# A change to a kernel

A Trainium2 kernel in raw Bass. Each change is traced through the code before it is run; then its result is given, and at the end why.

## The inputs

The reference program's inputs, by name, type and shape:

~~~text
x: float32 [4, 512, 256]
ctx_1024: float32 [4, 1024, 256]
mask_BxSxS2_bf1: bool [4, 512, 1024]
L0_xattn_w_sim: float32 [768]
L0_xattn_b_sim: float32 [1]
L0_xattn_W_qv: float32 [1024, 256]
L0_xattn_b_qv: float32 [256]
L0_ffn_gate_w: float32 [12, 256]
L0_ffn_expert_bias: float32 [12]
L0_ffn_w1: float32 [8, 512, 256]
L0_ffn_w2: float32 [8, 256, 512]
L1_xattn_Wq: float32 [256, 256]
L1_xattn_Wkv: float32 [256, 512]
L1_xattn_Wo: float32 [256, 256]
L1_ffn_Wg: float32 [256, 8]
L1_ffn_alpha: float32 [8]
L1_ffn_ln_w: float32 [8, 256]
L1_ffn_ln_b: float32 [8, 256]
L1_ffn_fc1_w: float32 [8, 256, 1024]
L1_ffn_fc1_b: float32 [8, 1024]
L1_ffn_fc2_w: float32 [8, 1024, 256]
L1_ffn_fc2_b: float32 [8, 256]
~~~

## The kernel

This version passes the check below. Parts that the changes do not touch are left out, as marked.

~~~python
from collections import namedtuple
from contextlib import ExitStack
import numpy as np
import concourse.bass as bass
from concourse import mybir
F32 = mybir.dt.float32
BF16 = mybir.dt.bfloat16
F32R = mybir.dt.float32r
I32 = mybir.dt.int32
U8 = mybir.dt.uint8
ALU = mybir.AluOpType
ACT = mybir.ActivationFunctionType
# ... lines 13 to 15 left out
B, S, D = 4, 512, 256
# ... lines 17 to 91 left out
def attention0(nc, m, dram):
    with ExitStack() as ctx:
# ... lines 94 to 148 left out
        with nc.Block() as block:
# ... lines 150 to 184 left out
            def _(pe):
# ... lines 186 to 196 left out
                def scores(b, t):
                    q = b % 2
                    if t == 0:
                        pe.wait_ge(s["u_lo"], b * KD + KD)
                        pe.wait_ge(s["raw_lo"], b * 4 + 2)
                    if b or t == LAST:
                        pe.wait_ge(s["exp_done"], b * TB + t if b else 1)
                    elif t == 2:
                        pe.wait_ge(s["enc_t_ready"], KD)
                    ts = slice(t * P, (t + 1) * P)
                    for half in range(2):
                        hs = slice(half * 512, (half + 1) * 512)
                        mm = three_passes([(u_hi[q][:, k, ts], u_lo[q][:, k, ts], ct_hi[q][:, k, hs], ct_lo[q][:, k, hs])
                                           for k in range(KD)], bank(b, t)[:, hs], True, True)
                    mm.then_inc(s["qk_done"], 1)
                def turn(g):
                    pe.wait_ge(s["prob_ready"], g + 1)
                    for half, done in enumerate(("tp_lo", "tp_hi")):
                        if g:
                            pe.wait_ge(s["pt_lo"], g * 2 + half - 1)
                        for j in range(JC // 2):
                            at = half * 512 + j * P
                            mm = nc.tensor.transpose(tp[half][:, j * P:(j + 1) * P], prob[g % 2][:, at:at + P], ident)
                        mm.then_inc(s[done], 1)
                def values(b, pair, part):
                    q = b % 2
                    pe.wait_ge(s["pt_lo"], (b * TB + pair * 2 + 2) * 2)
                    if pair == 0 and part == 0:
                        pe.wait_ge(s["raw_lo"], b * 4 + 4)
                        if b:
                            pe.wait_ge(s["hq_a"], b)
                            pe.wait_ge(s["hq_d"], b)
                    ts = slice(pair * 2 * P, (pair + 1) * 2 * P)
                    js = range(part * (JC // 2), (part + 1) * (JC // 2))
                    for k in range(KD):
                        ks = slice(k * P, (k + 1) * P)
                        mm = three_passes([(cn_hi[q][:, j, ks], cn_lo[q][:, j, ks], pt_hi[:, j, ts], pt_lo[:, j, ts])
                                           for j in js], av[:, k * S + ts.start:k * S + ts.stop], part == 0, part == 1)
                    if pair and part:
                        mm.then_inc(s["av_done"], 1)
# ... lines 237 to 286 left out
                scores(0, 0)
                scores(0, 1)
                scores(0, 2)
                turn(0)
                scores(0, 3)
# ... lines 292 to 296 left out
                values(0, 0, 0)
                for b in range(1, B + 1):
                    p, now, more = b - 1, b < B, b < B - 1
                    if now:
                        scores(b, 0)
# ... lines 302 to 311 left out
                    values(p, 0, 1)
                    if now:
                        scores(b, 1)
# ... lines 315 to 317 left out
                    values(p, 1, 0)
                    if now:
                        scores(b, 2)
                        turn(b * TB + 1)
                    weighted_rows(p)
                    values(p, 1, 1)
                    if now:
                        scores(b, 3)
                        turn(b * TB + 2)
                        values(b, 0, 0)
# ... lines 328 to 610 left out
def attention1(nc, m, dram, e):
    with ExitStack() as ctx:
# ... lines 613 to 644 left out
        xb = ps("xb", [P, S])
        av = ps("av", [P, S])
        ident = m.const[:, C_IDENT:C_IDENT + P]
        names = ("wo_in y0_in0 y0_in1 y1_in y2_in y3_in x_sum sum_p sum_d1 sum_d2 sum_d3 x_bn stat sqrt_done ctx_in0 ctx_in1 ctx_in2 ctx_in3 mask_in mfin_ready minf_ready ctx_hi ctx_lo xn_ready xn_tp "
                 "xn_hi xn_lo q_done q_hi q_lo k_done k_hi k_lo v_done v_in qk_done max_done exp_done inv_done prob_ready "
                 "tp_lo tp_hi pt_act pt_dve av_done att_ready proj_done x_ready").split()
# ... lines 651 to 729 left out
        def gpsimd(pool):
# ... lines 731 to 742 left out
            def add_experts(b, k):
                part = (b - 1) * 2 + k
# ... lines 745 to 753 left out
                pool.wait_ge(s["sum_p"], (part + 1) * TB)
                if k:
                    pool.wait_ge(s[f"sum_d{b}"], 16)
                nc.gpsimd.dma_start(m.x[:, b * TB:(b + 1) * TB, :], scaled[k], accum_op=ALU.add).then_inc(s[f"sum_d{b}"], 16)
            pool.wait_ge(s["xn_ready"], TB)
            for k in range(2):
                add_experts(1, k)
            for b in range(B):
                for u in range(UP):
                    normal(b, u)
                    if b == 0 and u < 2:
                        add_experts(2, u)
                    if b == 0 and 1 <= u <= 2:
                        add_experts(3, u - 1)
                    if b < B - 1:
                        if u in (3, 5):
                            ctx_low(b + 1, u - 3)
                            ctx_low(b + 1, u - 2)
                        if u >= TB:
                            mask_tile(pool, b + 1, u - TB)
        def tensor(pe):
            def three_passes(out, parts):
                pairs = [p for part in parts for p in three(*part)]
                for n, (lhs, rhs) in enumerate(pairs):
                    mm = nc.tensor.matmul(out, lhs, rhs, start=(n == 0), stop=(n == len(pairs) - 1))
                return mm
            def turn_x(k, bank):
                for t in range(TB):
                    mm = nc.tensor.transpose(bank[:, t * P:(t + 1) * P], xn[:, t, k * P:(k + 1) * P], ident)
                mm.then_inc(s["xn_tp"], 1)
            def k_proj(c, half, bank):
                cs = slice(c * P, (c + 1) * P)
                hs = slice(half * 512, (half + 1) * 512)
                three_passes(bank, [(wkv_hi[:, k, cs], wkv_lo[:, k, cs], ctx_hi[:, k, hs], ctx_lo[:, k, hs])
                                       for k in range(KD)]).then_inc(s["k_done"], 1)
            def q_proj(c, bank, ahead=False):
                cs = slice(c * P, (c + 1) * P)
                for k in range(KD):
                    if ahead:
                        pe.wait_ge(s["xn_lo"], k + 1)
                    pairs = three(wq_hi[:, k, cs], wq_lo[:, k, cs], xn_hi[:, k, :], xn_lo[:, k, :])
                    for n, (lhs, rhs) in enumerate(pairs):
                        mm = nc.tensor.matmul(bank, lhs, rhs, start=(k == 0 and n == 0), stop=(k == KD - 1 and n == 2))
                mm.then_inc(s["q_done"], 1)
            def v_proj(c, bank):
                for j in range(2):
                    js = slice((c * 2 + j) * P, (c * 2 + j + 1) * P)
                    mm = three_passes(bank[:, j * D:(j + 1) * D],
                                      [(ctx_hi[:, k, js], ctx_lo[:, k, js], wkv_hi[:, k, D:2 * D], wkv_lo[:, k, D:2 * D])
                                       for k in range(KD)])
                mm.then_inc(s["v_done"], 1)
            def scores(b, u):
                hp, t = divmod(u, TB)
                ts = slice(t * P, (t + 1) * P)
                if t == 0:
                    pe.wait_ge(s["k_lo"], (b * KD + hp) * 2 + 2)
                    pe.wait_ge(s["q_lo" if b or u else "q_hi"], b * KD + hp + 1)
                if b or u:
                    pe.wait_ge(s["max_done"], unit(b, u, 0))
                for half in range(2):
                    hs = slice(half * 512, (half + 1) * 512)
                    for n, (qx, kx) in enumerate(three(q_hi, q_lo, k_hi, k_lo)):
                        if b == 0 and u == 0 and n == 2:
                            pe.wait_ge(s["q_lo"], 1)
                        for side in range(2):
                            rows = slice(side * HD, (side + 1) * HD)
                            mm = nc.tensor.matmul(sc[side][:, hs], qx[rows, hp, ts], kx[rows, hp, hs],
                                                  start=(n == 0), stop=(n == 2))
                mm.then_inc(s["qk_done"], 1)
            def turn(b, u, side):
                n = unit(b, u, side)
                pe.wait_ge(s["prob_ready"], n + 1)
                for half, (done, kept) in enumerate((("tp_lo", "pt_act"), ("tp_hi", "pt_dve"))):
                    if n:
                        pe.wait_ge(s[kept], n)
                    for j in range(JC // 2):
                        at = half * 512 + j * P
                        mm = nc.tensor.transpose(tp[half][:, j * P:(j + 1) * P], prob[(2 * u + side) % 4][:, at:at + P], ident)
                    mm.then_inc(s[done], 1)
            def values(b, m, part):
# ... lines 834 to 839 stand in the diff
                    for side in range(2):
                        mm = nc.tensor.matmul(av[side * HD:(side + 1) * HD, pair_cols(pair)], v[:, j, hp * 2 + side, :],
                                              pt[side][:, j, pair_cols(pair)], start=(j == 0), stop=(j == JC - 1))
                if part:
                    mm.then_inc(s["av_done"], 1)
            def project(b, half, bank):
                for t in range(2):
                    for k in range(KD):
                        mm = nc.tensor.matmul(bank[:, t * D:(t + 1) * D], heads_out(b, k, half)[:, t * P:(t + 1) * P],
                                              wo[:, k, :], start=(k == 0), stop=(k == KD - 1))
                mm.then_inc(s["proj_done"], 1)
            pe.wait_ge(e["split_lo"], PARTS)
            pe.wait_ge(e["y_ready"], 2 + NB)
            k_proj(0, 0, xb[:])
            k_proj(0, 1, av[:])
            k_proj(1, 0, sc[0][:, 0:512])
            k_proj(1, 1, sc[0][:, 512:1024])
            v_proj(0, sc[1][:, 0:512])
            v_proj(1, sc[1][:, 512:1024])
            pe.wait_ge(s["k_lo"], 2)
            v_proj(2, av[:])
            v_proj(3, xb[:])
            for _ in range(17):
                nc.tensor.matmul(tp[0][:], ctx_hi[:, 0, 0:P], ctx_hi[:, 0, 0:S], start=True, stop=True)
            pe.wait_ge(s["xn_ready"], TB)
            for k in range(KD):
                turn_x(k, tp[k])
            pe.wait_ge(s["v_in"], 4)
# ... lines 868 to 895 stand in the diff
                    v_proj(0, xb[:])
                turn(b, 1, 0)
                if before:
                    pe.wait_ge(s["v_in"], b * 4 + 1)
# ... lines 900 to 926 stand in the diff
                        pe.wait_ge(s["x_ready"], b * 2)
# ... lines 928 to 963 stand in the diff
            pe.wait_ge(s["pt_dve"], B * UP * 2)
            project(B - 1, 1, tp[1])
        def scalar(act):
            def x_norm(b, t):
                act.wait_ge(s["stat"], 15)
                nc.scalar.activation(xn[:, t, :], m.x[:, ds(b * TB + t, 1), :].rearrange("p a d -> p (a d)"), ACT.Identity,
                                     scale=m.rstd[:, ds(b * TB + t, 1)], bias=m.nmr[:, ds(b * TB + t, 1)]).then_inc(s["xn_ready"], 1)
            def ctx_high(b, p):
                k, hs = ctx_piece(p)
                act.wait_ge(s[f"ctx_in{p}"], b * 16)
                act.wait_ge(s["v_in"], b * 4)
                nc.scalar.activation(ctx_hi[:, k, hs], ctx_raw(b, p), ACT.Copy).then_inc(s["ctx_hi"], 1)
            def x_high(b, k, bank):
                act.wait_ge(s["xn_tp"], b * KD + k + 1)
                nc.scalar.activation(xn_hi[:, k, :], bank[:], ACT.Copy).then_inc(s["xn_hi"], 1)
            def k_high(b, c, half, bank):
                act.wait_ge(s["k_done"], (b * KD + c) * 2 + half + 1)
                nc.scalar.activation(k_hi[:, c, half * 512:(half + 1) * 512], bank, ACT.Copy).then_inc(s["k_hi"], 1)
            def q_high(b, c, bank):
                act.wait_ge(s["q_done"], b * KD + c + 1)
                nc.scalar.activation(q_hi[:, c, :], bank[:], ACT.Copy, scale=SCALE).then_inc(s["q_hi"], 1)
            def keep_v(b, c, bank):
                act.wait_ge(s["v_done"], b * 4 + c + 1)
                nc.scalar.activation(v[:, 2 * c:2 * c + 2, :, :],
                                     bank.rearrange("p (j h d) -> p j h d", h=H, d=HD), ACT.Copy).then_inc(s["v_in"], 1)
            def exponentials(b, u, side):
                w = (2 * u + side) % 4
                act.wait_ge(s["max_done"], unit(b, u, side) + 1)
                nc.scalar.activation(prob[w][:], prob[w][:], ACT.Exp, scale=-1.0, bias=nmax[:, w:w + 1],
                                     accum_out=rsum[:, w:w + 1]).then_inc(s["exp_done"], 1)
            def keep_first(b, u, side):
                t = u % TB
                act.wait_ge(s["tp_lo"], unit(b, u, side) + 1)
                nc.scalar.activation(pt[side][:, 0:4, t * P:(t + 1) * P], tp[0][:].rearrange("p (j i) -> p j i", i=P),
                                     ACT.Copy).then_inc(s["pt_act"], 1)
            def keep_heads(b, m):
                hp, pair = divmod(m, 2)
                act.wait_ge(s["av_done"], b * 4 + m + 1)
                nc.scalar.activation(heads_out(b, hp, pair), av[:, pair_cols(pair)], ACT.Copy).then_inc(s["att_ready"], 1)
            def keep_and_exp(b, u):
                if u:
                    keep_first(b, u - 1, 0)
                elif b:
                    keep_first(b - 1, 7, 0)
                exponentials(b, u, 0)
                exponentials(b, u, 1)
            def root(b, more, steps):
                act.wait_ge(s["stat"], steps)
                nc.scalar.activation(m.std[:, cols(b, more)], m.var[:, cols(b, more)], ACT.Sqrt,
                                     bias=m.const[:, C_EPS:C_EPS + 1]).then_inc(s["sqrt_done"], 1)
            act.sem_inc(s["ctx_hi"], PIECES)
            k_high(0, 0, 0, xb[:])
            k_high(0, 0, 1, av[:])
            k_high(0, 1, 0, sc[0][:, 0:512])
            k_high(0, 1, 1, sc[0][:, 512:1024])
            keep_v(0, 0, sc[1][:, 0:512])
            keep_v(0, 1, sc[1][:, 512:1024])
            keep_v(0, 2, av[:])
            keep_v(0, 3, xb[:])
            root(0, 1, 6)
            for k in range(KD):
                x_high(0, k, tp[k])
            q_high(0, 0, xb)
            for b in range(B):
                before, more = b > 0, b < B - 1
                if before:
# ... lines 1030 to 1044 stand in the diff
                if before:
                    keep_v(b, 1, xb[:])
# ... lines 1047 to 1055 stand in the diff
                if more:
                    ctx_high(b + 1, 0)
                    ctx_high(b + 1, 1)
# ... lines 1059 to 1093 stand in the diff
        def vector(dve):
            def x_low(b, k, bank):
                dve.wait_ge(s["xn_hi"], b * KD + k + 1)
                nc.vector.tensor_tensor(xn_lo[:, k, :], bank[:], xn_hi[:, k, :], ALU.subtract).then_inc(s["xn_lo"], 1)
            def add_experts(n):
                half, k, t = n // TB, n // 2 % 2, n // TB * 2 + n % 2
                if n % TB == 0:
                    dve.wait_ge(s[f"y0_in{half}"], 32)
                if k:
                    dve.wait_ge(s["x_sum"], n - 1)
                nc.vector.scalar_tensor_tensor(m.x[:, t, :], y_of[0][k][:, t, :], m.g[:, k, t:t + 1], m.x[:, t, :],
                                               ALU.mult, ALU.add).then_inc(s["x_sum"], 1)
            def summed(b):
                if b:
                    dve.wait_ge(s[f"sum_d{b}"], 32)
                else:
                    dve.wait_ge(s["x_sum"], 2 * TB)
                batch_stats(nc, m, b).then_inc(s["x_bn"], 1)
            def k_low(b, c, half, bank):
                hs = slice(half * 512, (half + 1) * 512)
                dve.wait_ge(s["k_hi"], (b * KD + c) * 2 + half + 1)
                nc.vector.tensor_tensor(k_lo[:, c, hs], bank, k_hi[:, c, hs], ALU.subtract).then_inc(s["k_lo"], 1)
            def q_low(b, c, bank):
                dve.wait_ge(s["q_hi"], b * KD + c + 1)
                nc.vector.scalar_tensor_tensor(q_lo[:, c, :], bank[:], SCALE, q_hi[:, c, :],
                                               ALU.mult, ALU.subtract).then_inc(s["q_lo"], 1)
            def maximum(b, u, side):
                t, w = u % TB, (2 * u + side) % 4
                if side == 0:
                    dve.wait_ge(s["qk_done"], b * UP + u + 1)
                    dve.wait_ge(s["minf_ready"], b * TB + t + 1)
                apart(m, dve)
                nc.vector.tensor_tensor_reduce(out=prob[w][:], in0=sc[side][:], in1=minf[:, t, :], scale=-1.0,
                                               scalar=BIG, op0=ALU.add, op1=ALU.min,
                                               accum_out=nmax[:, w:w + 1]).then_inc(s["max_done"], 1)
            def invert(b, u, side):
                w = (2 * u + side) % 4
                dve.wait_ge(s["exp_done"], unit(b, u, side) + 1)
                nc.vector.reciprocal(rinv[:, w:w + 1], rsum[:, w:w + 1]).then_inc(s["inv_done"], 1)
            def keep_second(b, u, side):
                t = u % TB
                dve.wait_ge(s["tp_hi"], unit(b, u, side) + 1)
                nc.vector.tensor_copy(pt[side][:, 4:8, t * P:(t + 1) * P], tp[1][:].rearrange("p (j i) -> p j i", i=P)
                                      ).then_inc(s["pt_dve"], 1)
            def add_projection(b, half, bank):
                dve.wait_ge(s["proj_done"], b * 2 + half + 1)
                xs = m.x[:, ds(b * TB + 2 * half, 2), :]
                nc.vector.tensor_tensor(xs, xs, bank[:].rearrange("p (t d) -> p t d", d=D),
                                        ALU.add).then_inc(s["x_ready"], 1)
            def new_stats(b):
                dve.wait_ge(s["x_ready"], b * 2 + 2)
                batch_stats(nc, m, b).then_inc(s["x_bn"], 1)
            def both_maxima(b, u):
                maximum(b, u, 0)
                maximum(b, u, 1)
            def keep_and_inverse(b, u):
                if u:
                    keep_second(b, u - 1, 0)
                elif b:
                    keep_second(b - 1, 7, 0)
                invert(b, u, 0)
                invert(b, u, 1)
            def late_scale(b, more, steps, roots):
                inverse_std(nc, m, dve, s["stat"], s["sqrt_done"], cols(b, more), steps, roots)
                nc.vector.scalar_tensor_tensor(m.nmr[:, cols(b, more)], m.mean[:, cols(b, more)], -1.0, m.rstd[:, cols(b, more)],
                                               ALU.mult, ALU.mult).then_inc(s["stat"], 1)
            k_low(0, 0, 0, xb[:])
            k_low(0, 0, 1, av[:])
            k_low(0, 1, 0, sc[0][:, 0:512])
            k_low(0, 1, 1, sc[0][:, 512:1024])
            for n in range(TB):
                add_experts(n)
            for n in range(TB, 2 * TB):
                add_experts(n)
            summed(0)
            dve.wait_ge(s["x_bn"], 1)
            variance(nc, m, dve, s["stat"], cols(0))
            inverse_std(nc, m, dve, s["stat"], s["sqrt_done"], cols(0))
            for t in range(TB):
                normalise(nc, m, xn[:, t, :], t).then_inc(s["xn_ready"], 1)
            for k in range(KD):
                x_low(0, k, tp[k])
            q_low(0, 0, xb)
            for b in range(B):
                before, more = b > 0, b < B - 1
                both_maxima(b, 0)
                if before:
# ... lines 1181 to 1188 stand in the diff
                if b == 0:
                    summed(1)
                q_low(b, 1, xb)
                keep_and_inverse(b, 1)
                keep_second(b, 0, 1)
                both_maxima(b, 2)
                keep_second(b, 1, 0)
                invert(b, 2, 0)
                invert(b, 2, 1)
                keep_second(b, 1, 1)
                if not before:
                    summed(2)
                both_maxima(b, 3)
                keep_and_inverse(b, 3)
                keep_second(b, 2, 1)
                if b == 0:
                    summed(3)
                    dve.wait_ge(s["x_bn"], B)
                    variance(nc, m, dve, s["stat"], cols(1, B - 1), 7)
                both_maxima(b, 4)
                if b == 0:
                    late_scale(1, B - 1, 7, 2)
                if before:
                    add_projection(b - 1, 0, xb)
                keep_and_inverse(b, 4)
                if before:
                    add_projection(b - 1, 1, xb)
                keep_second(b, 3, 1)
                both_maxima(b, 5)
# ... lines 1218 to 1233 stand in the diff
                keep_and_inverse(b, 7)
                keep_second(b, 6, 1)
                if before:
                    new_stats(b - 1)
            keep_second(B - 1, 7, 0)
            keep_second(B - 1, 7, 1)
            dve.wait_ge(s["x_bn"], 2 * B - 1)
            variance(nc, m, dve, s["stat"], cols(0, B - 1), 15)
            late_scale(0, B - 1, 15, 3)
            add_projection(B - 1, 0, xb)
            add_projection(B - 1, 1, tp[1])
        return Programs(sync, tensor, scalar, vector, gpsimd, s)
def experts(nc, m, dram, layer):
    first = layer == 0
    ne = 12 if first else E
    F = 512 if first else 1024
    FC = F // P
    FH = FC // 2
    HC = FH * P
    WL = LANES if first else 2
    PAIRS = T // 2
    TPX = 3
    ACT_TILES = 4
    LAST = slice(T - TB, T)
    DVE_LOW, PE_LOW, DVE_LAST = ((0, 1, 2, 3), (4, 5), (6, 7)) if first else ((0, 1), (2, 3, 4), (5, 6, 7))
    HIGH_AT = (1, 3, 5, 7) if first else (3, 5)
    LOW_LATE = PE_LOW[len(PE_LOW):] if first else PE_LOW[-1:]
    LANES_ACT = 8 if first else 0
    CH = FC // 2
    STEPS = 6
    tag = "b_" if first else "d_"
    with ExitStack() as ctx:
        sem = lambda n: nc.alloc_semaphore(name=tag + n)
        sb = lambda n, s, d=F32: ctx.enter_context(nc.sbuf_tensor(tag + n, s, d))
        ident = m.const[:, C_IDENT:C_IDENT + P]
        c16 = lambda at, n: m.c16[:, at - C_ONES:at - C_ONES + n]
        w2 = sb("w2", [P, E, FC, 2, D], F32R)
        if first:
            w1 = [sb(f"w1_{q}", [P, KD, F])[:] for q in range(WL)]
            xn_all = sb("xn_all", [P, T, D])[:]
            raw = sb("raw", [P, PARTS, 512])
        else:
            xw = sb("xw", [P, T * D])
            xn_all = xw[:].rearrange("p (t d) -> p t d", d=D)
            w1 = [xw[:, q * KD * F:(q + 1) * KD * F].rearrange("p (k f) -> p k f", f=F) for q in range(WL)]
            b1, ln_w, ln_b = m.b1, m.ln_w, m.ln_b
            b2 = sb("b2", [P, E, D])
        gate_slot = sb("gate_slot", [P, NBX])
        gate_at = sb("gate_at", [P, NBX], I32)
        row_slot = sb("row_slot", [P, NBX], I32)
        take_slot = sb("take_slot", [P, NBX], I32)
        expert_of = sb("expert_of", [1, NBX], I32)
        g = m.g if first else sb("g", [P, 2, T])
        wz = sb("wz", [P, T])
        scratch = ExitStack()
        sr = lambda n, s, d=F32: scratch.enter_context(nc.sbuf_tensor(tag + n, s, d))
        logit = sr("logit", [P, ne, T])
        logit2 = sr("logit2", [P, ne, T])
        grid = sr("grid", [P, ne, T])
        cum = sr("cum", [P, E * T + 1])
        over = sr("over", [P, E, T])
        place = sr("place", [P, E, T])
        spot = sr("spot", [P, 2, E, T])
        val = sr("val", [P, 2 * T, 2, NBX], BF16)
        xt = sr("xn_t", [P, TPX * 2 * KD * P])
        xn_t = [xt[:, q * 2 * KD * P:(q + 1) * 2 * KD * P].rearrange("p (a k t) -> p a k t", a=2, k=KD) for q in range(TPX)]
        gw = sr("gw", [P, KD, ne])
        ebias = sr("ebias", [P, ne])
        pick = sr("pick", [P, 2, ne, T])
        top = sr("top", [P, 2, T])
        idx = sr("idx", [P, 2, T])
        zero = sr("zero", [P, 2, T])
        dlog = sr("dlog", [P, T])
        e2 = sr("e2", [P, T])
        den = sr("den", [P, T])
        galpha = sr("galpha", [P, 2, E, T])
        asum = sr("asum", [P, 2, T])
        load = sr("load", [P, E * T], BF16)
        count = sr("count", [P, E])
        nblk = sr("nblk", [P, E])
# ... lines 1314 to 1369 left out
        def flat_part(tile, part):
            return tile[:, ds(part, 1), :].rearrange("p a j -> p (a j)")
# ... lines 1372 to 1473 left out
        def scalar(act):
# ... lines 1475 to 1529 left out
            def step(n, j, turn):
# ... lines 1531 to 1549 left out
                if first:
                    part = split_part(n, j, turn)
                    if part is not None:
                        act.wait_ge(s["raw_in"], 48)
                        nc.scalar.activation(flat_part(m.split_hi, part), flat_part(raw, part), ACT.Copy).then_inc(s["split_hi"], 1)
# ... lines 1555 to 1673 left out
        def vector(dve):
# ... lines 1675 to 1841 left out
            def step(n, j, turn):
# ... lines 1843 to 1848 left out
                if first:
                    part = split_part(n, j, turn)
                    if part is not None:
                        dve.wait_ge(s["split_hi"], part + 1)
                        V.tensor_tensor(flat_part(m.split_lo, part), flat_part(raw, part), flat_part(m.split_hi, part),
# ... lines 1854 to 1964 left out
~~~

## The check

Each version is built for the chip and then run in the instruction-level simulator with its race detector on. The run must end, and the outputs must be finite and agree with the reference within bounds. A version can fail by a data race, a semaphore race, a deadlock, NaN or inf, wrong values, a read of memory that it has not written, or a refusal by the build. The simulator fills memory that was never written with NaN and refuses most reads of bytes that still belong to an earlier tile.

## Change 1, to the kernel above

~~~diff
--- before.py
+++ after.py
@@ -834,6 +834,7 @@
                 hp, pair = divmod(m, 2)
                 n = unit(b, 2 * m + 1, 1) + 1
                 pe.wait_ge(s["pt_dve" if part else "pt_act"], n)
+                pe.wait_ge(s["v_in"], b * 4 + 2 * part + 2)
                 if part == 0 and b * 4 + m >= 2:
                     pe.wait_ge(s["att_ready"], b * 4 + m - 1)
                 for j in range(part * JC // 2, (part + 1) * JC // 2):
@@ -868,28 +869,29 @@
             q_proj(0, xb[:], ahead=True)
             for b in range(B):
                 before, more = b > 0, b < B - 1
-                if not before:
+                if before:
+                    values(b - 1, 2, 0)
+                else:
                     pe.wait_ge(s["k_lo"], 4)
                     pe.wait_ge(s["v_in"], 2)
                 scores(b, 0)
                 if before:
                     k_proj(1, 0, xb[:])
                     turn(b - 1, 7, 0)
-                    values(b - 1, 2, 1)
+                    turn(b - 1, 7, 1)
                     pe.wait_ge(s["k_lo"], b * 4 + 3)
                     k_proj(1, 1, xb[:])
-                    turn(b - 1, 7, 1)
+                if before:
+                    values(b - 1, 2, 1)
                 scores(b, 1)
                 pe.wait_ge(s["k_lo"], b * 4 + 4)
                 q_proj(1, xb[:])
                 if not before:
                     pe.wait_ge(s["v_in"], 4)
                 turn(b, 0, 0)
+                turn(b, 0, 1)
                 if before:
                     values(b - 1, 3, 0)
-                turn(b, 0, 1)
-                if before:
-                    values(b - 1, 3, 1)
                 scores(b, 2)
                 if before:
                     pe.wait_ge(s["q_lo"], b * KD + 2)
@@ -900,27 +902,29 @@
                     v_proj(1, xb[:])
                 turn(b, 1, 1)
                 if before:
+                    values(b - 1, 3, 1)
+                scores(b, 3)
+                if before:
                     pe.wait_ge(s["v_in"], b * 4 + 2)
                     v_proj(2, xb[:])
-                scores(b, 3)
+                turn(b, 2, 0)
                 if before:
                     pe.wait_ge(s["v_in"], b * 4 + 3)
                     v_proj(3, xb[:])
-                turn(b, 2, 0)
+                turn(b, 2, 1)
+                values(b, 0, 0)
+                scores(b, 4)
                 pe.wait_ge(s["v_in"], b * 4 + 4)
-                values(b, 0, 0)
-                turn(b, 2, 1)
-                scores(b, 4)
                 if before:
                     pe.wait_ge(s["wo_in"], 16)
                     pe.wait_ge(s["att_ready"], b * 4)
                     project(b - 1, 0, xb)
                 turn(b, 3, 0)
-                values(b, 0, 1)
                 if before:
                     pe.wait_ge(s["x_ready"], b * 2 - 1)
                     project(b - 1, 1, xb)
                 turn(b, 3, 1)
+                values(b, 0, 1)
                 scores(b, 5)
                 if more:
                     if before:
@@ -928,36 +932,37 @@
                     pe.wait_ge(s["xn_ready"], b * TB + 2 * TB)
                     turn_x(0, xb)
                 turn(b, 4, 0)
-                values(b, 1, 0)
+                turn(b, 4, 1)
                 if more:
                     pe.wait_ge(s["xn_lo"], b * KD + KD + 1)
                     turn_x(1, xb)
-                turn(b, 4, 1)
+                values(b, 1, 0)
                 scores(b, 6)
                 if more:
                     pe.wait_ge(s["xn_lo"], b * KD + 2 * KD)
                     pe.wait_ge(s["ctx_lo"], b * PIECES + PIECES + 2)
                     k_proj(0, 0, xb[:])
                 turn(b, 5, 0)
-                values(b, 1, 1)
+                turn(b, 5, 1)
                 if more:
                     pe.wait_ge(s["k_lo"], b * 4 + 5)
                     pe.wait_ge(s["ctx_lo"], b * PIECES + 2 * PIECES)
                     k_proj(0, 1, xb[:])
-                turn(b, 5, 1)
+                values(b, 1, 1)
                 scores(b, 7)
                 if more:
                     pe.wait_ge(s["k_lo"], b * 4 + 6)
                     q_proj(0, xb[:])
+                else:
+                    values(b, 2, 0)
                 turn(b, 6, 0)
-                values(b, 2, 0)
                 turn(b, 6, 1)
+            values(B - 1, 2, 1)
             turn(B - 1, 7, 0)
-            values(B - 1, 2, 1)
-            turn(B - 1, 7, 1)
             pe.wait_ge(s["att_ready"], B * 4 - 1)
             pe.wait_ge(s["x_ready"], B * 2 - 2)
             project(B - 1, 0, xb)
+            turn(B - 1, 7, 1)
             values(B - 1, 3, 0)
             values(B - 1, 3, 1)
             pe.wait_ge(s["att_ready"], B * 4)
@@ -1030,15 +1035,14 @@
                     k_high(b, 1, 0, xb[:])
                 keep_and_exp(b, 0)
                 if before:
+                    keep_first(b - 1, 7, 1)
+                    k_high(b, 1, 1, xb[:])
+                if before:
                     keep_heads(b - 1, 2)
-                    k_high(b, 1, 1, xb[:])
-                    keep_first(b - 1, 7, 1)
                 q_high(b, 1, xb)
                 keep_and_exp(b, 1)
                 keep_first(b, 0, 1)
                 if before:
-                    keep_heads(b - 1, 3)
-                if before:
                     keep_v(b, 0, xb[:])
                 keep_first(b, 1, 0)
                 exponentials(b, 2, 0)
@@ -1047,9 +1051,13 @@
                 exponentials(b, 2, 1)
                 keep_first(b, 1, 1)
                 if before:
+                    keep_heads(b - 1, 3)
                     keep_v(b, 2, xb[:])
+                keep_first(b, 2, 0)
+                exponentials(b, 3, 0)
+                if before:
                     keep_v(b, 3, xb[:])
-                keep_and_exp(b, 3)
+                exponentials(b, 3, 1)
                 keep_first(b, 2, 1)
                 if b == 0:
                     root(1, B - 1, 13)
@@ -1059,35 +1067,35 @@
                     if b:
                         x_norm(b + 1, 0)
                 keep_and_exp(b, 4)
-                if b == 0:
-                    act.wait_ge(s["sum_d3"], 16)
-                keep_heads(b, 0)
                 keep_first(b, 3, 1)
                 if more:
                     for t in range(1 if b else 0, TB):
                         x_norm(b + 1, t)
+                if b == 0:
+                    act.wait_ge(s["sum_d3"], 16)
+                keep_heads(b, 0)
                 if more:
                     x_high(b + 1, 0, xb)
                 keep_and_exp(b, 5)
+                keep_first(b, 4, 1)
                 if more:
                     x_high(b + 1, 1, xb)
-                keep_first(b, 4, 1)
                 if more:
                     ctx_high(b + 1, 2)
                     ctx_high(b + 1, 3)
                 if more:
                     k_high(b + 1, 0, 0, xb[:])
                 keep_and_exp(b, 6)
-                keep_heads(b, 1)
+                keep_first(b, 5, 1)
                 if more:
                     k_high(b + 1, 0, 1, xb[:])
-                keep_first(b, 5, 1)
+                keep_heads(b, 1)
                 if more:
                     q_high(b + 1, 0, xb)
                 keep_and_exp(b, 7)
                 keep_first(b, 6, 1)
+            keep_heads(B - 1, 2)
             keep_first(B - 1, 7, 0)
-            keep_heads(B - 1, 2)
             keep_first(B - 1, 7, 1)
             keep_heads(B - 1, 3)
             root(0, B - 1, 21)
@@ -1181,8 +1189,8 @@
                     k_low(b, 1, 0, xb[:])
                 keep_and_inverse(b, 0)
                 if before:
+                    keep_second(b - 1, 7, 1)
                     k_low(b, 1, 1, xb[:])
-                    keep_second(b - 1, 7, 1)
                 if b == 0:
                     dve.wait_ge(s["sum_p"], 2 * TB)
                 both_maxima(b, 1)
@@ -1218,16 +1226,16 @@
                 if more:
                     x_low(b + 1, 0, xb)
                 keep_and_inverse(b, 5)
+                keep_second(b, 4, 1)
                 if more:
                     x_low(b + 1, 1, xb)
-                keep_second(b, 4, 1)
                 both_maxima(b, 6)
                 if more:
                     k_low(b + 1, 0, 0, xb[:])
                 keep_and_inverse(b, 6)
+                keep_second(b, 5, 1)
                 if more:
                     k_low(b + 1, 0, 1, xb[:])
-                keep_second(b, 5, 1)
                 both_maxima(b, 7)
                 if more:
                     q_low(b + 1, 0, xb)
~~~

### Trace

1. The hunks in order.
- `values`: adds a wait on `v_in` >= b*4+2*part+2.
- PE loop, first hunk: `values(b-1,2,0)` moves to the head of trip b. `turn(b-1,7,1)` and `turn(b,0,1)` move earlier, and the parts of m=2 and m=3 move. Touches `av`, `pt`, `tp`, `xb`.
- PE, second hunk: `values(b-1,3,1)` now follows `turn(b,1,1)`. `v_proj(2)` and `v_proj(3)` move down, and `values(b,0,*)` moves.
- PE, third hunk: `values(b,1,*)` moves after both turns. On the last trip `values(b,2,0)` precedes `turn(b,6,0)`. The tail is reordered.
- ACT: `keep_heads`, `keep_first` and `keep_v` are reordered, and `exponentials(b,3,*)` is split around `keep_v(b,3)`. The `sum_d3` wait travels with `keep_heads(0,0)`.
- DVE: `keep_second` moves before `k_low` or `x_low` in four places.

2. New wait. The definition of `unit` is left out. Its uses (`n` counts `prob_ready`, and B*UP*2 is the total) fit (b*UP+u)*2+side with UP=8. `values(0,0,0)` needs `v_in`>=2 and reads j 0..3, which `keep_v` 0 and 1 write. `values(b,0,1)` needs 4b+4, and `keep_v(b,3)` supplies it. For `values(b-1,2|3,*)` the need is at most 4b, which has already been passed. The reads of `v` are covered.

3. Is `v` overwritten too early? `keep_v(b,0)` writes j 0,1 after `v_proj(0)`, which PE issues after `values(b-1,3,0)`. `v_proj(2)` stands after `values(b-1,3,1)`, the last reader of j 4..7. The Trainium skill's TensorE page says matmuls complete in program order, so `v_done` covers both readers.

4. Is `pt` overwritten too early? m=2 reads tiles t=0,1, and the next writer needs `turn(b,0,0)`. Both parts of m=2 stand before `scores(b,1)`. m=3 reads t=2,3, and both its parts stand before `turn(b,2,0)`. Within a trip, `values(b,0,1)` is before `scores(b,5)`, hence before `turn(b,4,0)`. `values(b,1,1)` is before `scores(b,7)`, hence before `turn(b,6,0)`. This closes.

5. `prob` has four slots. `maximum(b,u)` reuses the slot of u-2 after `qk_done` of `scores(b,u)`. `turn(b,0,1)` is before `scores(b,2)`, `turn(b,1,1)` before `scores(b,3)`, `turn(b,2,1)` before `scores(b,4)`, and so on to `turn(b,5,1)` before `scores(b,7)`. `turn(b-1,7,1)` is before `scores(b,1)`. This closes.

6. Deadlock, middle trip b=1.
- `turn(0,7,1)` needs `keep_first(0,7,0)`, inside `keep_and_exp(1,0)`, and `keep_second(0,7,0)`. Both stand after the consumers of `k_proj(1,0)`, which PE already issued.
- `k_high(1,1,1)` needs `k_proj(1,1)`, before `values(0,2,1)`. `keep_heads(0,2)` then needs that `values`, and nothing PE waits for before it lies behind it.
- `v_proj(3)` waits `v_in` 7 from `keep_v(1,2)`. Ahead of that stands `keep_heads(0,3)`, needing `values(0,3,1)`, issued before `scores(1,3)`.
- `turn(1,2,1)` needs `keep_first(1,2,0)`, right after `keep_v(1,2)`.
- `turn(1,4,1)` needs `keep_first(1,4,0)`, behind `keep_heads(1,0)` and `x_high(2,0)`. Their producers `values(1,0,1)` and `turn_x(0)` were issued.
- `turn(1,6,1)` needs `keep_first(1,6,0)`, behind `keep_heads(1,1)` and `q_high(2,0)`, also issued.
No cycle appears. The tail is fine too: `keep_heads(B-1,2)` needs `values(B-1,2,1)`, issued first.

7. First-trip ACT order: `x_norm(1,t)` waits `stat` 15 from DVE's `late_scale`, which does not need `keep_heads(0,0)`. The `sum_d3` wait still precedes `keep_heads(0,0)`. The allocation behind `heads_out` is left out.

8. Accumulation in `av` ([P, 512] fp32, one bank). Each m runs part 0 and then part 1 with no other `av` start between: 2,0/2,1/3,0/3,1, then 0,0. The sides occupy different quadrants. No group loses its written bits.

9. `av` across engines. The two pairs share the bank. The skill's PSUM page says TensorE writing while ScalarE reads one bank × quadrant collides even at disjoint columns. So must `keep_heads` of m-1 be finished when `values(m,0)` starts? The wait `att_ready` >= b*4+m-1 covers only m-2, so other edges must cover m-1. Before the change, ACT placed `keep_heads` of m-1 ahead of the `keep_first` that `values(m,0)` awaits, for example `keep_heads(b,1)` before `keep_first(b,5,1)`.

10. After the change, each m in turn:
- m=0: `keep_heads(b-1,3)` now follows `keep_first(b,1,1)`. `values(b,0,0)` follows `turn(b,2,1)`, which waits for `keep_first(b,2,0)`, later on ACT's FIFO. Ordered.
- m=1: `turn(b,4,1)` waits for `keep_first(b,4,0)`, after `keep_heads(b,0)`. Ordered.
- m=3: `turn(b,0,1)` waits for `keep_first(b,0,0)`, after `keep_heads(b-1,2)`. In the tail, `keep_first(B-1,7,1)` follows `keep_heads(B-1,2)`. Ordered.
- m=2, not last: `turn(b,6,1)` waits for `keep_first(b,6,0)`, after `keep_heads(b,1)`. Ordered.

11. m=2 on the last trip, b=3. PE: `values(3,1,1)` increments `av_done` to 14, then `scores(3,7)`, then `values(3,2,0)` in the `else`, before `turn(3,6,0)`. Its waits are `pt_act` >= 108, met by `keep_first(3,5,1)`; `v_in` >= 14; and `att_ready` >= 13, met by `keep_heads(3,0)`. ACT now runs `keep_first(b, 5, 1)` and then `keep_heads(b, 1)`, so none of these covers `keep_heads(3,1)`. `scores(3,7)` waits only for `max_done` 110, the maxima of u=6 on DVE, which need no later ACT work. Nothing orders the ACT read of `av` pair 1 with the PE write of `av` pair 0, in the same bank and quadrants.

12. Does timing hide it? `scores(3,7)` puts twelve 512-column matmuls between, so physical overlap is not certain. The bytes differ, so only a bank-level ordering check would object; a detector that looks at bytes or real overlap could pass it.

13. DVE reorderings: `keep_second(b,4,1)` before `x_low(b+1,1)` needs `turn(b,4,1)`, which precedes `turn_x(1)`. `keep_second(b,5,1)` and `keep_second(b-1,7,1)` similarly match their turns. `xb` reuse keeps its `k_lo`, `xn_lo` and `v_in` waits.

14. Weighing: data, slots and progress close. The one opened place is the last-trip `values(B-1,2,0)` beside `keep_heads(B-1,1)` on the `av` bank. Every other such pair is ordered, here and in the old order. The forecast is a PSUM bank conflict, with real doubt because the columns are disjoint and the calls are some distance apart.

Verdict before the run: it fails with a data race (chance of passing: 39 in 100).

### Result

The version failed with a data race.

~~~text
PsumBankConflict: PSUM bank conflict (core 0): Activation READ(c_av) and the earlier PE WRITE(c_av) both use PSUM bank 7, partitions 0-31, and nothing orders them: the earlier instruction is PE instruction #3211 and engine Activation is only synchronized with PE instructions through #3196.
Prior Instruction I-5653 :  PE Matmult out=[dt.float32@c_av_set:[[512, 64], [1, 256]]] in=[dt.float32@c_pt0_set+512:[[4096, 128], [1, 256]], dt.float32@c_v_set+384:[[2048, 128], [1, 64]]] start_tensor_calc=False stop_tensor_calc=False tile_size=(128, 64) tile_position=(0, 0) 
Current Instruction I-6512 : ACT Activation wait:S[c_av_done]>=14 out=[dt.float32@c_att_t_set+256:[[1024, 128], [1, 256]]] in=[dt.float32@c_av_set+256:[[512, 128], [1, 256]], 0, 1, 0] func=ActivationFunctionType.Copy  update:S[c_att_ready]++1
~~~

## Trying a fix

Step 11 found it: the `c_av_done`>=14 read at column 256 is `keep_heads(3, 1)`; PE #3211, at column 0 with `c_v_set+384`, is the j=1, side 0 matmul of `values(3, 2, 0)`. Waiting for `att_ready` 14 instead of 13, in `values` itself, covers every m.

~~~diff
--- before.py
+++ after.py
@@ -836,6 +836,6 @@
                 pe.wait_ge(s["pt_dve" if part else "pt_act"], n)
                 pe.wait_ge(s["v_in"], b * 4 + 2 * part + 2)
-                if part == 0 and b * 4 + m >= 2:
-                    pe.wait_ge(s["att_ready"], b * 4 + m - 1)
+                if part == 0 and b * 4 + m >= 1:
+                    pe.wait_ge(s["att_ready"], b * 4 + m)
                 for j in range(part * JC // 2, (part + 1) * JC // 2):
                     for side in range(2):
~~~

Each group after the first now starts only when the previous `keep_heads` has read the bank. The risk is deadlock: `keep_heads(3, 1)` needs `av_done` 14, issued before `scores(3, 7)`, and `keep_first(3, 5, 1)`, whose turn is also issued. The other groups were already ordered after that read by their turns, so no cycle appears. A second, hidden fault on left-out lines is the remaining doubt. Chance of passing: 89 in 100.

The patched version passed the check.

The pass confirms that ordering the group's first `av` write after `keep_heads(3, 1)` removes the reported conflict, without deadlock; the patched version was not run on a chip. It cures the fault, and the change's new order stays. Given up is any overlap of `values(3, 2, 0)` with that copy. Other groups were already ordered by their turns; no other printed place needs mending, and the run does not test each group's wait alone.

## Why change 1 failed

The deciding rule is order per PSUM bank and partitions, as the message states it; disjoint columns do not lift it. Before the change, `keep_heads(b, 1)` stood ahead of `keep_first(b, 5, 1)`, which `turn(b, 6, 0)` and `values` awaited. The Trainium skill's PSUM page says that colliding reads mostly return wrong data, so a chip is exposed whenever the two overlap in time.

The trace in hindsight. The outcome and cause were both reached; step 11 decided it, with step 9's bank rule, and the patched version's pass agrees.
Step 1: "in four places" is false; `keep_second` moves ahead of `k_low` or `x_low` in three.
Step 11: "`pt_act` >= 108" is false; (3*8+5)*2+1+1 = 60. "`max_done` 110" is false; (3*8+7)*2 = 62. Its 14, 14 and 13 for `av_done`, `v_in` and `att_ready` recount correctly, and the finding stands.
Step 12's doubt whether disjoint columns would pass the detector was a guess; the message settles it, since columns 0 to 255 and 256 to 511 were refused.
Step 2 inferred `unit`, whose definition is left out, from its uses. Step 7 left the allocation behind `heads_out` open.

To carry over. When an evacuation copy, or a later matmul into its PSUM bank, is moved, check for each later matmul into the same bank and 32-partition quadrant, on the last trip's branch too, that some wait or chain of waits still implies the evacuation finished, even at disjoint columns.
